# Four rotating PSUM slots for the second expert product in the layer-2 edge loop, shared by the tensor and vector engines

A Trainium2 kernel in raw Bass, reviewed for correctness before it was run.

## The reference

~~~python
import numpy as np
import jax
import jax.numpy as jnp
def _softmax(x, axis=-1):
    return jax.nn.softmax(x, axis=axis)
def _gelu(x):
    return jax.nn.gelu(x, approximate=True)
def _silu(x):
    return jax.nn.silu(x)
def _sigmoid(x):
    return jax.nn.sigmoid(x)
def _layernorm(x, axis=-1, eps=1e-05):
    m = jnp.mean(x, axis=axis, keepdims=True)
    v = jnp.var(x, axis=axis, keepdims=True)
    return (x - m) / jnp.sqrt(v + eps)
def _scatter_add(tgt, idx, src, axis=0):
    return tgt.at[idx].add(src)
def _segment_sum(src, seg, n):
    return jax.ops.segment_sum(src, seg, n)
kernel_name = 'mk_gnn_ffn_d1_gnn_r8_0ffe34'
def setup_inputs(seed: int=0):
    np.random.seed(seed)
    _w = jnp.asarray
    def _rec_inputs():
        import jax
        import jax.numpy as jnp
        _gk = jax.random.key(seed)
        x = -0.0003713 + 1 * jax.random.normal(jax.random.fold_in(_gk, 1), (6250, 256), jnp.float32)
        src = jax.random.randint(jax.random.fold_in(_gk, 2), (100000,), 0, 6250, jnp.int32)
        dst = jnp.minimum((6250 * jax.random.uniform(jax.random.fold_in(_gk, 3), (100000,)) ** 2.0).astype(jnp.int32), 49999)
        _o = jnp.argsort(dst, stable=True)
        src = src[_o]
        dst = dst[_o]
        return (x, src, dst)
    x, src, dst = _rec_inputs()
    def _L0_gnn_setup():
        import jax, jax.numpy as jnp
        import numpy as np
        N = 6250
        E = 100000
        IN = 256
        H = 8
        C = 32
        NEG_SLOPE = 0.2
        LN_EPS = 1e-05
        def _gat_block(x, edge_index, W, att_src, att_dst, bias, ln_scale, ln_bias):
            src, dst = (edge_index[0], edge_index[1])
            h = (x @ W).reshape(N, H, C)
            a_src = jnp.einsum('nhc,hc->nh', h, att_src)
            a_dst = jnp.einsum('nhc,hc->nh', h, att_dst)
            alpha = jax.nn.leaky_relu(a_src[src] + a_dst[dst], NEG_SLOPE)
            amax = jax.ops.segment_max(alpha, dst, num_segments=N)
            amax = jnp.where(jnp.isfinite(amax), amax, 0.0)
            ex = jnp.exp(alpha - amax[dst])
            denom = jax.ops.segment_sum(ex, dst, num_segments=N)
            attn = ex / (denom[dst] + 1e-16)
            msg = h[src] * attn[:, :, None]
            out = jax.ops.segment_sum(msg, dst, num_segments=N)
            out = out.reshape(N, H * C) + bias
            out = out + x
            out = jax.nn.elu(out)
            mu = jnp.mean(out, axis=-1, keepdims=True)
            var = jnp.var(out, axis=-1, keepdims=True)
            return (out - mu) * jax.lax.rsqrt(var + LN_EPS) * ln_scale + ln_bias
        key = jax.random.key(seed)
        ks = jax.random.split(key, 8)
        x = jax.random.normal(ks[0], (N, IN), dtype=jnp.float32)
        edge_index = jax.random.randint(ks[1], (2, E), 0, N, dtype=jnp.int64)
        W = jax.random.normal(ks[2], (IN, H * C), dtype=jnp.float32) / np.sqrt(IN)
        att_src = jax.random.normal(ks[3], (H, C), dtype=jnp.float32) / np.sqrt(C)
        att_dst = jax.random.normal(ks[4], (H, C), dtype=jnp.float32) / np.sqrt(C)
        bias = jnp.zeros((H * C,), dtype=jnp.float32)
        ln_scale = jnp.ones((H * C,), dtype=jnp.float32)
        ln_bias = jnp.zeros((H * C,), dtype=jnp.float32)
        return {'x': x, 'edge_index': edge_index, 'W': W, 'att_src': att_src, 'att_dst': att_dst, 'bias': bias, 'ln_scale': ln_scale, 'ln_bias': ln_bias}
    _L0_gnn_all = _L0_gnn_setup()
    _L0_gnn_in = {k: v for k, v in _L0_gnn_all.items() if k in ('W', 'att_src', 'att_dst', 'bias', 'ln_scale', 'ln_bias')}
    del _L0_gnn_all
    def _L0_ffn_setup():
        import jax, jax.numpy as jnp
        import numpy as np
        B, N, D = (16, 512, 256)
        NUM_EXPERTS, TOP_K, HEADS = (4, 2, 4)
        N_EDGES = 131072
        LN_EPS = 1e-05
        def _layernorm(x, g, b):
            mu = x.mean(-1, keepdims=True)
            var = ((x - mu) ** 2).mean(-1, keepdims=True)
            return (x - mu) * jax.lax.rsqrt(var + LN_EPS) * g + b
        def _forward(x, edge_index, W_gat, att_src, att_dst, b_gat, ln_gamma, ln_beta, W1, b1, W2, b2):
            Bc, Nc, Dc = x.shape
            M = Bc * Nc
            x_flat = x.reshape(M, Dc)
            h = (x_flat @ W_gat).reshape(M, HEADS, NUM_EXPERTS)
            loops = jnp.arange(M, dtype=edge_index.dtype)
            src = jnp.concatenate([edge_index[0], loops])
            dst = jnp.concatenate([edge_index[1], loops])
            a_src = (h * att_src).sum(-1)
            a_dst = (h * att_dst).sum(-1)
            e = jax.nn.leaky_relu(a_src[src] + a_dst[dst], negative_slope=0.2)
            e_max = jax.ops.segment_max(e, dst, num_segments=M)
            ee = jnp.exp(e - e_max[dst])
            denom = jax.ops.segment_sum(ee, dst, num_segments=M)
            alpha = ee / (denom[dst] + 1e-16)
            msg = h[src] * alpha[:, :, None]
            agg = jax.ops.segment_sum(msg, dst, num_segments=M).reshape(M, HEADS * NUM_EXPERTS) + b_gat
            scores = _layernorm(agg, ln_gamma, ln_beta).reshape(M, HEADS, NUM_EXPERTS).mean(1)
            scores = scores.reshape(Bc, Nc, NUM_EXPERTS)
            topk_s, topk_i = jax.lax.top_k(scores, TOP_K)
            w = jax.nn.softmax(topk_s, axis=-1)
            out = jnp.zeros_like(x)
            for ei in range(NUM_EXPERTS):
                g = jnp.where(topk_i == ei, w, 0.0).sum(-1)
                hh = jax.nn.gelu(x @ W1[ei] + b1[ei], approximate=False)
                out = out + g[..., None] * (hh @ W2[ei] + b2[ei])
            return out
        key = jax.random.key(seed)
        ks = jax.random.split(key, 8)
        s = 0.05
        return {'x': jax.random.normal(ks[0], (B, N, D), jnp.float32), 'W_gat': jax.random.normal(ks[1], (D, HEADS * NUM_EXPERTS), jnp.float32) * s, 'att_src': jax.random.normal(ks[2], (HEADS, NUM_EXPERTS), jnp.float32) * s, 'att_dst': jax.random.normal(ks[3], (HEADS, NUM_EXPERTS), jnp.float32) * s, 'b_gat': jnp.zeros((HEADS * NUM_EXPERTS,), jnp.float32), 'ln_gamma': jnp.ones((HEADS * NUM_EXPERTS,), jnp.float32), 'ln_beta': jnp.zeros((HEADS * NUM_EXPERTS,), jnp.float32), 'W1': jax.random.normal(ks[4], (NUM_EXPERTS, D, 2 * D), jnp.float32) * s, 'b1': jnp.zeros((NUM_EXPERTS, 2 * D), jnp.float32), 'W2': jax.random.normal(ks[5], (NUM_EXPERTS, 2 * D, D), jnp.float32) * s, 'b2': jnp.zeros((NUM_EXPERTS, D), jnp.float32), 'edge_index': jax.random.randint(ks[6], (2, N_EDGES), 0, B * N, jnp.int32)}
    _L0_ffn_all = _L0_ffn_setup()
    _L0_ffn_in = {k: v for k, v in _L0_ffn_all.items() if k in ('W_gat', 'att_src', 'att_dst', 'b_gat', 'ln_gamma', 'ln_beta', 'W1', 'b1', 'W2', 'b2', 'edge_index')}
    del _L0_ffn_all
    return {'x': x, 'src': src, 'dst': dst, 'L0_gnn_W': _L0_gnn_in['W'], 'L0_gnn_att_src': _L0_gnn_in['att_src'], 'L0_gnn_att_dst': _L0_gnn_in['att_dst'], 'L0_gnn_bias': _L0_gnn_in['bias'], 'L0_gnn_ln_scale': _L0_gnn_in['ln_scale'], 'L0_gnn_ln_bias': _L0_gnn_in['ln_bias'], 'L0_ffn_W_gat': _L0_ffn_in['W_gat'], 'L0_ffn_att_src': _L0_ffn_in['att_src'], 'L0_ffn_att_dst': _L0_ffn_in['att_dst'], 'L0_ffn_b_gat': _L0_ffn_in['b_gat'], 'L0_ffn_ln_gamma': _L0_ffn_in['ln_gamma'], 'L0_ffn_ln_beta': _L0_ffn_in['ln_beta'], 'L0_ffn_W1': _L0_ffn_in['W1'], 'L0_ffn_b1': _L0_ffn_in['b1'], 'L0_ffn_W2': _L0_ffn_in['W2'], 'L0_ffn_b2': _L0_ffn_in['b2'], 'L0_ffn_edge_index': _L0_ffn_in['edge_index']}
def reference(x, src, dst, L0_gnn_W, L0_gnn_att_src, L0_gnn_att_dst, L0_gnn_bias, L0_gnn_ln_scale, L0_gnn_ln_bias, L0_ffn_W_gat, L0_ffn_att_src, L0_ffn_att_dst, L0_ffn_b_gat, L0_ffn_ln_gamma, L0_ffn_ln_beta, L0_ffn_W1, L0_ffn_b1, L0_ffn_W2, L0_ffn_b2, L0_ffn_edge_index):
    import jax
    import jax.numpy as jnp
    def _L0_gnn_ref(x, edge_index, W, att_src, att_dst, bias, ln_scale, ln_bias):
        import jax, jax.numpy as jnp
        import numpy as np
        N = 6250
        E = 100000
        IN = 256
        H = 8
        C = 32
        NEG_SLOPE = 0.2
        LN_EPS = 1e-05
        def _gat_block(x, edge_index, W, att_src, att_dst, bias, ln_scale, ln_bias):
            src, dst = (edge_index[0], edge_index[1])
            h = (x @ W).reshape(N, H, C)
            a_src = jnp.einsum('nhc,hc->nh', h, att_src)
            a_dst = jnp.einsum('nhc,hc->nh', h, att_dst)
            alpha = jax.nn.leaky_relu(a_src[src] + a_dst[dst], NEG_SLOPE)
            amax = jax.ops.segment_max(alpha, dst, num_segments=N)
            amax = jnp.where(jnp.isfinite(amax), amax, 0.0)
            ex = jnp.exp(alpha - amax[dst])
            denom = jax.ops.segment_sum(ex, dst, num_segments=N)
            attn = ex / (denom[dst] + 1e-16)
            msg = h[src] * attn[:, :, None]
            out = jax.ops.segment_sum(msg, dst, num_segments=N)
            out = out.reshape(N, H * C) + bias
            out = out + x
            out = jax.nn.elu(out)
            mu = jnp.mean(out, axis=-1, keepdims=True)
            var = jnp.var(out, axis=-1, keepdims=True)
            return (out - mu) * jax.lax.rsqrt(var + LN_EPS) * ln_scale + ln_bias
        return _gat_block(x, edge_index, W, att_src, att_dst, bias, ln_scale, ln_bias)
    def _L0_ffn_ref(x, W_gat, att_src, att_dst, b_gat, ln_gamma, ln_beta, W1, b1, W2, b2, edge_index):
        import jax, jax.numpy as jnp
        import numpy as np
        B, N, D = (16, 512, 256)
        NUM_EXPERTS, TOP_K, HEADS = (4, 2, 4)
        N_EDGES = 131072
        LN_EPS = 1e-05
        def _layernorm(x, g, b):
            mu = x.mean(-1, keepdims=True)
            var = ((x - mu) ** 2).mean(-1, keepdims=True)
            return (x - mu) * jax.lax.rsqrt(var + LN_EPS) * g + b
        def _forward(x, edge_index, W_gat, att_src, att_dst, b_gat, ln_gamma, ln_beta, W1, b1, W2, b2):
            Bc, Nc, Dc = x.shape
            M = Bc * Nc
            x_flat = x.reshape(M, Dc)
            h = (x_flat @ W_gat).reshape(M, HEADS, NUM_EXPERTS)
            loops = jnp.arange(M, dtype=edge_index.dtype)
            src = jnp.concatenate([edge_index[0], loops])
            dst = jnp.concatenate([edge_index[1], loops])
            a_src = (h * att_src).sum(-1)
            a_dst = (h * att_dst).sum(-1)
            e = jax.nn.leaky_relu(a_src[src] + a_dst[dst], negative_slope=0.2)
            e_max = jax.ops.segment_max(e, dst, num_segments=M)
            ee = jnp.exp(e - e_max[dst])
            denom = jax.ops.segment_sum(ee, dst, num_segments=M)
            alpha = ee / (denom[dst] + 1e-16)
            msg = h[src] * alpha[:, :, None]
            agg = jax.ops.segment_sum(msg, dst, num_segments=M).reshape(M, HEADS * NUM_EXPERTS) + b_gat
            scores = _layernorm(agg, ln_gamma, ln_beta).reshape(M, HEADS, NUM_EXPERTS).mean(1)
            scores = scores.reshape(Bc, Nc, NUM_EXPERTS)
            topk_s, topk_i = jax.lax.top_k(scores, TOP_K)
            w = jax.nn.softmax(topk_s, axis=-1)
            out = jnp.zeros_like(x)
            for ei in range(NUM_EXPERTS):
                g = jnp.where(topk_i == ei, w, 0.0).sum(-1)
                hh = jax.nn.gelu(x @ W1[ei] + b1[ei], approximate=False)
                out = out + g[..., None] * (hh @ W2[ei] + b2[ei])
            return out
        return _forward(x, edge_index, W_gat, att_src, att_dst, b_gat, ln_gamma, ln_beta, W1, b1, W2, b2)
    edge_index = jnp.stack([src, dst])
    x = x + _L0_gnn_ref(_layernorm(x, axis=-1), edge_index, L0_gnn_W, L0_gnn_att_src, L0_gnn_att_dst, L0_gnn_bias, L0_gnn_ln_scale, L0_gnn_ln_bias)
    x = x + _L0_ffn_ref(_layernorm(x, axis=-1)[None], L0_ffn_W_gat, L0_ffn_att_src, L0_ffn_att_dst, L0_ffn_b_gat, L0_ffn_ln_gamma, L0_ffn_ln_beta, L0_ffn_W1, L0_ffn_b1, L0_ffn_W2, L0_ffn_b2, L0_ffn_edge_index)[0]
    return x
_drawn_inputs = setup_inputs
def setup_inputs(seed=0):
    import zlib
    import numpy as np
    out = dict(_drawn_inputs(seed))
    spreads = {'L0_gnn_bias': (0.0, 0.1),
     'L0_gnn_ln_scale': (1.0, 0.2),
     'L0_gnn_ln_bias': (0.0, 0.1),
     'L0_ffn_b_gat': (0.0, 0.1),
     'L0_ffn_ln_gamma': (1.0, 0.2),
     'L0_ffn_ln_beta': (0.0, 0.1),
     'L0_ffn_b1': (0.0, 0.296),
     'L0_ffn_b2': (0.0, 0.1)}
    factors = {'L0_ffn_att_dst': 3.076}
    for name, (base, spread) in spreads.items():
        noise = np.random.default_rng([zlib.crc32(name.encode()), seed]).standard_normal(out[name].shape)
        drawn = base * np.exp(spread * noise) if base else spread * noise
        out[name] = jnp.asarray(drawn.astype(out[name].dtype))
    for name, factor in factors.items():
        out[name] = (out[name] * factor).astype(out[name].dtype)
    return out
~~~

## The kernel before

This version passed the check below.

Parts that the change does not touch are left out, as marked.

~~~python
import concourse.bass as bass
from concourse import mybir
from contextlib import ExitStack
N = 6250
T = 49
NP = T * 128
D = 256
BLK = 128
CH = 4
NSL = 4
CG = 8
RUN = 7
RING = 6
HB = 512
HC = 344
HW = HC + 50
LAST = N - 1 - 48 * 128
ONE = 2.0 ** 124 * 1024 / 1052
SPREAD = 16.0
PRE2 = 8
LATE = 3
class Tick:
    def __init__(self, sem):
        self.sem, self.n = sem, 0
    def one(self):
        self.n += 1
        return self.sem, 1
    def now(self):
        return self.sem, self.n
class Graph:
    pass
def build(nc, x_d, src_d, dst_d, W_d, as_d, ad_d, bias_d, lns_d, lnb_d, Wg_d, gas_d, gad_d, bg_d, gam_d, bet_d,
# ... lines 33 to 35 left out
    ALU = mybir.AluOpType
    ACT = mybir.ActivationFunctionType
    X = mybir.AxisListType.X
    ctx = ExitStack()
    with ctx:
        def sb(name, shape, dt=f32):
            return ctx.enter_context(nc.sbuf_tensor(name, shape, dt))
        def pb(name, shape, dt=f32):
            return ctx.enter_context(nc.psum_tensor(name, shape, dt))
        def sem(name):
            return ctx.enter_context(nc.semaphore(name))
        def sems(names):
            return [sem(n) for n in names.split()]
        flags = sb("flags", [1, 16], i32)
        g1, g2 = Graph(), Graph()
        g1.n, g1.E, g1.J, g1.H, g1.C = 1, 100000, 782, 8, 32
        g2.n, g2.E, g2.J, g2.H, g2.C = 2, 131072, 1024, 4, 4
        for q in (g1, g2):
# ... lines 54 to 61 left out
            q.table = nc.dram_tensor(f"table{q.n}", (NP, q.P), f32).ap()
            q.asrc = nc.dram_tensor(f"asrc{q.n}", (NP, q.H), f32).ap()
            q.tm_d = nc.dram_tensor(f"tm{q.n}", (2 * q.K * 128,), i16).ap()
# ... lines 65 to 77 left out
        def runs_of(i):
            return range(0 if i == 0 else (CG * i - 1) // RUN + 1, (CG * i + CG - 1) // RUN + 1)
        ROUNDS = NC2 // W2
        home = sb("home", [128, 1664 + 784 + (T + 1) * g2.AR])
# ... lines 82 to 85 left out
        Y_d = nc.dram_tensor("Y", (25, 4, 128, 2 * D), f32).ap()
# ... lines 87 to 103 left out
        gB = sb("gB", [128, 3, 16])
        b2B = sb("b2B", [128, 4, D])
        b1c = sb("b1c", [128, 4, 4])
        iota = sb("iota", [128, 128])
# ... lines 108 to 132 left out
        DR = Sall[:, 2048:3072].bitcast(f16).rearrange("p (s n) -> p s n", s=2)
# ... lines 134 to 143 left out
        dlT_d = nc.dram_tensor("dlT1", (NC1, 128), f16).ap()
# ... lines 145 to 162 left out
        def tmp(i, dt, n=1024):
            ap = big[:, i * 1024:i * 1024 + n]
            return ap.bitcast(dt) if dt != f32 else ap
        def xtmp(i, dt, n=1024):
            ap = x_f[:, i * 1024:i * 1024 + n]
            return ap.bitcast(dt) if dt != f32 else ap
        R1S, R1D = tmp(6, i32, 896), tmp(7, i32, 896)
        dF, dI, dV, okF, sF = tmp(3, f32, 896), tmp(2, i32, 896), tmp(1, f32, 896), tmp(4, f32, 896), tmp(5, f32, 896)
# ... lines 171 to 176 left out
        FIRST, MORE, LAG = 4, 4, 9
        xgroups = [(0, FIRST), (FIRST, 10), (10, 20), (20, 34), (34, T)]
        XEND = [hi - 1 for _, hi in xgroups]
        def stats_by(i):
            return min(FIRST + MORE * (i + 1), T)
        ROOT_AT, FACTOR_AT = [2, 5, 9, 16, 25], [0, 2, 5, 9, 13]
        NB = 8
# ... lines 184 to 199 left out
        CT = [x_f[:, 7680 + 64 * n:7744 + 64 * n].bitcast(f16) for n in range(2)]
# ... lines 201 to 212 left out
        def turn_at(k):
            return 5 * k + 2
        def column(j):
            return j // HB * HB + j % 16 * (HB // 16) + j % HB // 16
        def hot_at(g):
            return 5 * (g // 4) + g % 4 + 3
        hot_bank = pbank[6]
        Gbf = Gb[:, :, :, :].rearrange("p s c r -> p (s c r)")
        W1s = Gbf[:, 0:2048].rearrange("p (w k f) -> p w k f", w=2, k=2)
        W2s = Gbf[:, 2048:4096].rearrange("p (w f d) -> p w f d", w=2, f=4)
        Gt2 = [z.rearrange("p (c r) -> p c r", r=g2.P) for z in (g1.dl[:, 0:512], g1.tab[:, 0:512], early[:, 4096:4608])]
        Mb = [z.bitcast(b16).rearrange("p (c w r) -> p c w r", w=3, c=W2) for z in (g1.tmf[:, 0:960], iota16[:, 128:1088])]
# ... lines 225 to 228 left out
        dlT2_d = nc.dram_tensor("dlT2", (K2 * 128, 128), f16).ap()
        tab3f = g2.dl[:, 0:600].bitcast(b16)
        tabw = g2.dl[:, 600:984].bitcast(b16).rearrange("p (s n) -> p s n", s=2)
        z2 = [z.rearrange("p s c h -> p (s c h)")[:, 0:64].rearrange("p (c h) -> p c h", h=4) for z in (zb, zc)]
        hh = early[:, 0:4096].rearrange("p (s f n) -> p s f n", s=2, f=4)
        Yb = [z.rearrange("p (t d) -> p t d", t=2)
              for z in (idx1f[:, 0:512], idx1f[:, 512:1024], idx1f[:, 1024:1536])]
        NYB = len(Yb)
# ... lines 237 to 239 left out
        whole = [z[:, 1536 * n:1536 * n + 1536] for z, n in ((early, 0), (early, 1), (Gbf, 0), (Gbf, 1), (early, 2))]
        b2f = b2B[:, :, :].rearrange("p e d -> p (e d)")
        pieces = [Gbf[:, 3072:3584], Gbf[:, 3584:4096], g1.dl[:, 0:512], g1.tab[:, 0:512]]
        pieces += [STb[:, 512 * n:512 * n + 512] for n in range(2)] + [g2.dl[:, 512 * n:512 * n + 512] for n in range(2)]
        pieces += [g1.tmf[:, 0:1024].bitcast(f32), iota16[:, 0:1024].bitcast(f32), b2f[:, 0:512], b2f[:, 512:1024]]
        pieces += [idx1f[:, 512 * n:512 * n + 512] for n in range(3)]
        NW, NY = len(whole), len(whole) + len(pieces) // 3
        def Y_at(n, ei):
            if ei == 3:
                return xT[:, 2 * n:2 * n + 2, 0:D]
            k = n % NY
            z = whole[k][:, 512 * ei:512 * ei + 512] if k < NW else pieces[3 * (k - NW) + ei]
            return z.rearrange("p (t d) -> p t d", t=2)
        def wait_y(e, n):
            k = n % NY
            e.wait_ge(v_y, len(downs))
            e.wait_ge(l_y2[k], (16 if k < NW else 48) * (n // NY + 1) + y_base[k])
        farS, farD = xtmp(2, i32, 896), xtmp(3, i32, 896)
# ... lines 258 to 274 left out
        def outs(n):
            return min(8 * (n + 1 - len([k for k in pe_pairs if k <= n])), 4 * (T - len(pe_tiles)))
        def wait_read(e, n):
            if n in pe_pairs:
# ... lines 279 to 310 left out
        l_w1, l_y = sems("l_w10 l_w11"), sems("l_y0 l_y1 l_y2")
        p_up, a_gel, p_dn, v_y = sems("p_up a_gel p_dn v_y")
        s_sc, a_sc, v_out, l_o = sems("s_sc a_sc v_out l_o")
        l_yr = sems("l_yr0 l_yr1 l_yr2 l_yr3 l_yr4 l_yr5")
# ... lines 315 to 319 left out
        left_d = nc.dram_tensor("left2", (128, J2), i16).ap()
        def sort_order():
            yield 2000, [("keys",)]
            for b in range(T):
                yield 500, [("cmask", b)]
            for n in range(4):
                yield 3000, [("offsets", n)]
            yield 6000, [("map",)]
            for w in range(2):
                yield 1500, [("row", w)]
            for b in range(T + 1):
                yield 2000, ([("pmask", b)] if b < T else []) + ([("pick", b - 1)] if b else [])
            yield 4000, [("left",)]
            for n in range(7):
                yield 4500, [("fields", n)]
            for n in range(9):
                yield 3300, [("codes", n)]
            yield 3000, [("lanes",)]
            for j in range(2 * HB + 8):
                ops = [("place", j - 8)] if j >= 8 else []
                if j < 2 * HB:
                    ops += [("turn", j // 16)] if j % 16 == 0 else [("hot", j // 4)] if j % 4 == 2 else []
                if 6 <= j < 2 * HB + 6:
                    ops.append(("onehots", j - 6))
                yield 400, ops
                if j == HB + 7:
                    for n in range(4):
                        yield 3000, [("decode", 0, n)]
            for n in range(4):
                yield 3000, [("decode", 1, n)]
        sort_steps, due, spent = [], [], 0
        for cost, step in sort_order():
            sort_steps.append(step)
            due.append(spent)
            spent += cost
        FILL1 = (NG1 - 5) * CG
        sort_slots = [[] for _ in range(FILL1 + 1)]
        for step, t in zip(sort_steps, due):
            sort_slots[min(t * FILL1 // spent, FILL1)].extend(step)
        LATE_FOLD = 34
        LEFT_AT = next(n for n, ops in enumerate(sort_slots) if ("left",) in ops) // CG
        def sort_at(n):
            return sort_slots[n] if n < len(sort_slots) else []
        def ffn_order():
            def up(bi):
                for f in range(4):
                    if groups[blk[bi][1]][1] == 4:
                        yield [("up", bi, f, 0)]
                        yield [("up", bi, f, 1)]
                    else:
                        yield [("up", bi, f, 0), ("up", bi, f, 1)]
            def down(bi):
                for j in range(groups[blk[bi][1]][1]):
                    yield [("down", bi, j)]
            yield from up(0)
            for bi in range(len(blk)):
                ups, dns = list(up(bi + 1)) if bi + 1 < len(blk) else [], list(down(bi))
                while ups or dns:
                    yield from ups[0:2] + dns[0:1]
                    ups, dns = ups[2:], dns[1:]
                if blk[bi][1] == 12 and blk[bi][0] + 2 < 4:
                    yield [("weights", blk[bi][0] + 2)]
        ffn_steps = list(ffn_order())
        NFILL2 = 4 * CH * ROUNDS
        taken = [PRE2 + n * (len(ffn_steps) - PRE2) // NFILL2 for n in range(NFILL2 + 1)]
        taken += [len(ffn_steps)] * (2 * 4 * CH)
        def ffn_at(n):
            return [op for s in ffn_steps[taken[n]:taken[n + 1]] for op in s] if n >= 0 else []
        downs = {}
        for bi, (_, gi) in enumerate(blk):
            for j in range(groups[gi][1]):
                downs[(bi, j)] = len(downs)
        last_down = {bi: downs[(bi, groups[gi][1] - 1)] for bi, (_, gi) in enumerate(blk)}
        stores, slot_of = {}, {}
        ny = 0
        for (bi, j), n in downs.items():
            if blk[bi][0] == 3:
                continue
            slot_of[n] = ny
            if j % 2 or groups[blk[bi][1]][1] == 1:
                stores[n] = ny % NYB
                ny += 1
        y_end = [16 * len([1 for s in stores.values() if s == k]) for k in range(NYB)]
        def sp_ffn(sp, op):
            if op[0] == "weights":
                ei = op[1]
                s = ei % 2
                if ei >= 2:
                    sp.wait_ge(p_up, 4 * 13 * (ei - 1))
                sp.dma_start(W1s[:, s, :, :], W1_d[ei].rearrange("(k p) f -> p k f", p=128)).then_inc(l_w1[s], 16)
                if ei >= 2:
                    sp.wait_ge(p_dn, last_down[13 * (ei - 1) - 1] + 1)
                sp.dma_start(W2s[:, s, :, :], W2_d[ei].rearrange("(f p) d -> p f d", p=128)).then_inc(l_w1[s], 16)
            if op[0] == "down":
                _, bi, j = op
                n = downs[(bi, j)]
                if n in stores:
                    ei, gi = blk[bi]
                    t0, nt = groups[gi]
                    ti, k, sl = t0 + j, (1 if nt == 1 else 2), stores[n]
                    sp.wait_ge(v_y, n + 1)
                    sp.dma_start(Y_d[ti // 2, ei, :, 0:k * D], Yb[sl][:, 0:k, :].rearrange("p t d -> p (t d)")).then_inc(l_y[sl], 16)
        def sp_rows2(sp, m, n, base):
            r = n - 2 * base
            if r >= 2:
                sp.wait_ge(m["v_st"], r - 1)
            sp.dma_start(DR2[:, n % 2, :], dlT2_d[8 * n:8 * n + 8, :].rearrange("c n -> (c n)").partition_broadcast(128)).then_inc(
                m["l_dr"][n % 2], 16)
        def sp_edges2(sp, m, lo, hi, base, fill):
            nf = 0
            sp_rows2(sp, m, 2 * lo, base)
            sp_rows2(sp, m, 2 * lo + 1, base)
            for i in range(lo, hi + 2):
                for u in range(4):
                    if u in (1, 2) and i + 1 < hi:
                        sp_rows2(sp, m, 2 * i + 1 + u, base)
                    for k in range(CH):
                        if fill:
                            for op in ffn_at(nf):
                                sp_ffn(sp, op)
                            nf += 1
        def sp_runs(sp, buf, ap, done):
            for lo, hi in ((0, 96), (96, FULL1)):
                sp.dma_start(buf[lo:hi, :], ap[lo * 896:hi * 896].rearrange("(p j) -> p j", j=896)).then_inc(done, 16)
            sp.dma_start(buf[FULL1:FULL1 + 1, 0:g1.E - 896 * FULL1], ap[896 * FULL1:g1.E].rearrange("(p j) -> p j", p=1)).then_inc(done, 16)
        def sp_far_peaks(sp):
            reg = sp.alloc_register("sp_farp")
            sp.wait_ge(s_flag, 2)
            sp.load([reg], flags[0:1, 1:2])
            with sp.If_ne(reg, 0):
                sp.wait_ge(s_farp, 1)
                sp_runs(sp, farD, dst_d, l_farp)
                sp_runs(sp, farS, src_d, l_farp)
            sp.free_register(reg)
        def sp_far(sp):
            reg = sp.alloc_register("sp_far")
# ... lines 456 to 463 left out
        def sync_program(sp):
# ... lines 465 to 479 left out
            for i in range(T):
# ... lines 481 to 495 left out
                if i == 17:
                    sp.dma_start(b2B[:, :, :].rearrange("p e d -> p (e d)"), b2_d.rearrange("e d -> (e d)").partition_broadcast(128),
                                 **slow).then_inc(l_w, 16)
            sp_far_peaks(sp)
# ... lines 500 to 560 left out
            for n in range(NY):
                if n == NW - 1:
                    sp.wait_ge(main2["p_sm"], DONE2)
                    sp.wait_ge(v_y, len(downs))
                if n == NY - 1:
                    sp.wait_ge(v_mg, 1)
# ... lines 567 to 724 left out
        def a_ffn(a, op):
            if op[0] == "up" and op[3] == 1:
# ... lines 727 to 730 left out
                if bi >= 2:
                    a.wait_ge(p_dn, last_down[bi - 2] + 1)
                a.activation(hh[:, bi % 2, f, 0:nt * 128], pbank[b][:, 0:nt * 128], ACT.Gelu,
                             bias=b1c[:, ei, f:f + 1]).then_inc(a_gel, 1)
        def a_edges2(a, m, lo, hi, base, fill, tag):
# ... lines 736 to 912 left out
        GE = [7, 15, 23, 31, 39, 45, 48]
        LASTG = len(GE) - 1
        GL = [0] + [e + 1 for e in GE[:-1]]
        def group_of(i):
            return next(g for g, e in enumerate(GE) if i <= e)
        def mid_order():
            vo, ao, po, go = [], [], [], []
            ready2, ready3, l_next, t_next, f_next, x_next, b_next = -1, -1, 0, 0, 0, 0, 0
            late, late2, late3 = [], [], []
            for k in range(200):
# ... lines 923 to 967 left out
                if x_next == T and all(x[0] < k for x in late):
                    return vo, ao, po, go
        B3 = 2 * (3 + 3 + 2 + 2)
        mid_v, mid_a, mid_p, mid_g = mid_order()
        v_at, a_at, p_at, g_at = ({op: n + 1 for n, op in enumerate(o)} for o in (mid_v, mid_a, mid_p, mid_g))
        def mid_A(i):
            return pbank[5 + i % 2][:, 0:256]
        def mid_B(i):
            return pbank[(7, 4)[i % 2]][:, 0:256]
        def mid_F(g):
            return pbank[2 + g % 2][:, 0:24 * (GE[g] - GL[g] + 1)].rearrange("p (t c) -> p t c", c=24)
        def p_features(pe, q, Wx, i, m):
            M = q.F + 2 * q.H
# ... lines 981 to 1004 left out
        def p_peaks(pe, q, n):
            H = q.H
# ... lines 1007 to 1010 left out
        def peak_views(q):
            H = q.H
            return (Sb[:, 0, 1, 0:1], Sb[:, 0, 1, 8:8 + H],
                    (x_f[:, 1024:] if q.n == 1 else early)[:, 0:q.NCH * H].rearrange("p (c h) -> p c h", h=H), Sb[:, 1, 0, :],
                    Sb[:, 2:4, :, :].rearrange("p s c n -> p (s c n)")[:, 0:H * 128].rearrange("p (h n) -> p h n", n=128))
        def p_true_peaks(pe, q, flagged, ready):
            H = q.H
# ... lines 1018 to 1123 left out
        def p_sort(pe, op):
            if op[0] == "cmask":
                b = op[1]
                pe.wait_ge(v_mk, b + 1)
                for h in range(2):
                    t = pe.matmul(pbank[5 + h][:, :], Z16[:, 48 - b:176 - b], msk[b % 3][:, HB * h:HB * h + HB], start=b == 0, stop=b == T - 1)
                t.then_inc(p_mk, 1)
            if op == ("offsets", 0):
                pe.wait_ge(s_dg, 1)
                pe.matmul(pbank[7][:, 0:2 * T], ones[:, :], dg.rearrange("p w b -> p (w b)"), start=True, stop=True).then_inc(p_tot2, 1)
            if op[0] == "map":
                p_map_row(pe, g2, s_tm2, 1, (5, 6))
            if op[0] == "pmask":
                b = op[1]
                pe.wait_ge(v_mk, T + b + 1)
                if b == 0:
                    pe.wait_ge(s_base, 1)
                    pe.wait_ge(s_map2, 4)
                for h in range(2):
                    n = 2 * b + h
                    if n >= 3:
                        pe.wait_ge(v_pk, n - 2)
                    pe.matmul(pbank[5 + n % 3][:, :], tri16, msk[(T + b) % 3][:, HB * h:HB * h + HB], start=True, stop=False)
                    pe.matmul(pbank[5 + n % 3][:, :], selq[:, b:b + 1].broadcast_to([128, 128]), base16[:, HB * h:HB * h + HB],
                              start=False, stop=True).then_inc(p_ps, 1)
            if op == ("codes", 8):
                pe.wait_ge(s_lane, 1)
                pe.matmul(pbank[7][:, 0:128], laneT.rearrange("p b j -> p (b j)"), ident16[:, :], start=True, stop=True).then_inc(p_hot, 1)
            if op[0] == "turn":
                k = op[1]
                if k == 0:
                    pe.wait_ge(s_lane, 2)
                else:
                    pe.wait_ge(a_av, turn_at(k) - 2)
                pe.matmul(hot_bank[:, 0:128], C16[k // 32][:, k % 32:8 * HB:HB // 16], ident16[:, :],
                          start=True, stop=True).then_inc(p_hot, 1)
            if op[0] == "hot":
                g = op[1]
                pe.wait_ge(a_av, hot_at(g) - 2)
                pe.matmul(hot_bank[:, :], CT[g // 4 % 2], lanes[:, g % 4 * 512:g % 4 * 512 + 512], start=True, stop=True).then_inc(
                    p_hot, 1)
            if op[0] == "place":
                j = op[1]
                n, w = j % NB, j // HB
                A = Av[j // 4 % 4][:, j % 4 * 128:j % 4 * 128 + 128]
                pe.wait_ge(v_bv, j + 1)
                pe.wait_ge(a_av, hot_at(j // 4) - 1)
                pe.matmul(pbank[5 + 2 * w][:, 0:HW], A, Bv[n], start=j % HB == 0, stop=j % HB == HB - 1).then_inc(p_pl, 1)
        def p_ffn(pe, op):
            if op[0] == "up":
                _, bi, f, k = op
                ei, gi = blk[bi]
                t0, nt = groups[gi]
                n, w, b = 4 * bi + f, ei % 2, 5 + (4 * bi + f) % 2
                if k == 0:
                    if f == 0 and gi == 0:
                        pe.wait_ge(l_w1[w], 32 * (ei // 2 + 1))
                    if n >= 2:
                        pe.wait_ge(a_gel, n - 1)
                t = pe.matmul(pbank[b][:, 0:nt * 128], W1s[:, w, k, f * 128:f * 128 + 128],
                              xT[:, t0:t0 + nt, k * 128:k * 128 + 128], start=k == 0, stop=k == 1)
                if k == 1:
                    t.then_inc(p_up, 1)
            if op[0] == "down":
                _, bi, j = op
                ei, gi = blk[bi]
                n, w = downs[(bi, j)], ei % 2
                b = (4, 7)[n % 2]
                if n >= 2:
                    pe.wait_ge(v_y, n - 1)
                for f in range(4):
                    if j == 0:
                        pe.wait_ge(a_gel, 4 * bi + f + 1)
                    t = pe.matmul(pbank[b][:, 0:D], hh[:, bi % 2, f, j * 128:j * 128 + 128], W2s[:, w, f, :], start=f == 0, stop=f == 3)
                t.then_inc(p_dn, 1)
        def p_edges2(pe, m, lo, hi, base, fill):
            nf = 0
            def lookups(n):
                i, u = divmod(n, 4)
                r = i - base
                pe.wait_ge(m["a_tw"], n - 4 * base + 1)
                pe.wait_ge(m["v_st"], 2 * r + u // 2 + 1)
                if r >= 2:
                    pe.wait_ge(m["v_z"], 4 * (r - 2) + 1)
                for k in range(u * CH, u * CH + CH):
                    t = pe.matmul(pbank[i % 2][:, 24 * k:24 * k + 24], ST2[:, k // 8, k % 8, :], tabw[:, i % 2, 24 * k:24 * k + 24],
                                  start=True, stop=True)
                t.then_inc(m["p_ad"], 1)
            for i in range(lo, hi + 2):
                for u in range(4):
                    for k in range(CH):
                        c = (i - 2) * W2 + u * CH + k
                        if c >= lo * W2:
                            rc = c - base * W2
                            if u == 0 and k == 0:
                                pe.wait_ge(m["v_ms"], 6 * (i - 2 - base) + 6)
                            if k == 0:
                                pe.wait_ge(m["v_oh"], 4 * (i - 2 - base) + u + 1)
                            if rc >= 16 and rc % 8 == 0:
                                pe.wait_ge(m["v_wh"], rc // 8 - 1)
                            pe.matmul(pbank[2 + c // 8 % 2][:, c % 8 * 60:c % 8 * 60 + 60], S2[:, i % 2, u * CH + k, :],
                                      Mb[i % 2][:, u * CH + k, :, :], start=True, stop=True).then_inc(m["p_sm"], 1)
                        if k == 0 and u >= 2 and i < hi:
                            lookups(4 * i + 2 * u - 4)
                            lookups(4 * i + 2 * u - 3)
                        if fill:
                            for op in ffn_at(nf):
                                p_ffn(pe, op)
                            nf += 1
        def tensor_program(pe):
            pe.wait_ge(s_c, 10)
            for i in range(T + 2):
                p_features(pe, g1, Wx1, i, i)
                if i == 1:
                    pe.wait_ge(s_fold, 1)
                    for k in range(2):
                        t = pe.matmul(pbank[7][:, 0:272], ones[:, :], Wx1[:, k, :], start=k == 0, stop=k == 1)
                    t.then_inc(p_cm, 1)
                if i == 30:
                    pe.wait_ge(s_cnt, 1)
                    pe.matmul(pbank[7][:, 128:129], ones[:, :], small[:, 0:1], start=True, stop=True)
                    pe.matmul(pbank[7][:, 0:128], dF[:, 0:1].broadcast_to([128, 128]), ident[:, :], start=True, stop=True).then_inc(p_tot, 1)
                if i == 44:
                    pe.wait_ge(s_map, 1)
                    for k in range(RUN):
                        t = pe.transpose(pbank[5 + k // 4][:, k % 4 * 128:k % 4 * 128 + 128], sF[:, 128 * k:128 * k + 128], ident[:, :])
                        if k in (3, RUN - 1):
                            t.then_inc(p_map, 1)
            pe.wait_ge(a_td, T)
            p_peaks(pe, g1, 0)
            p_far_peaks(pe)
            for i in range(NG1 + 2):
                if 1 <= i <= NG1:
                    pe.wait_ge(v_oT, i)
                    if i >= 2:
                        pe.wait_ge(a_w32, i - 1)
                    for k in range(CG):
                        t = pe.transpose(pbank[0][:, :].bitcast(b16)[:, k * 128:k * 128 + 128], ST1[:, (i - 1) % 2, k, :], ident16[:, :])
                    t.then_inc(p_tp, 1)
                for k in range(CG):
                    c = (i - 2) * CG + k
# ... lines 1265 to 1346 left out
        def vector_program(v):
# ... lines 1348 to 1601 left out
            def bc16(ap):
                return ap.unsqueeze(1).broadcast_to([128, T, 16])
            def col(ap, n):
                return ap.unsqueeze(2).broadcast_to([128, T, n])
            def heads(ap):
                return ap.rearrange("p t (h c) -> p t h c", c=4)
            r1, m1, ct = late_r1, late_m1, late_ct
            v.tensor_scalar(r1, acc2[:, 0:T, 16:20], 1e-16, None, ALU.add).then_inc(*c.one())
# ... lines 1610 to 1742 left out
        def shift_table(v, c, q, n):
            H = q.H
# ... lines 1745 to 1765 left out
        def finish_shift(v, c, q):
            H = q.H
# ... lines 1768 to 1785 left out
        def v_true_peaks(v, q, own):
            H = q.H
# ... lines 1788 to 2053 left out
        def v_sort(v, c, op, tile_counts):
# ... lines 2055 to 2261 left out
            if op[0] == "decode":
                w, step = op[1], op[2]
                R, E, M, L, A, Q = (t.bitcast(i32) for t in dcd)
                Ef, Mf, Lf, Af, Qf = dcd[1], dcd[2], dcd[3], dcd[4], dcd[5]
                if step == 0:
                    v.wait_ge(p_pl, HB * (w + 1))
                    v.tensor_copy(dcd[0], pbank[5 + 2 * w][:, 0:HC]).then_inc(*c.one())
                    once = pbank[5 + 2 * w][:, HC:HC + T]
                    if w == 0:
                        v.tensor_scalar(repeats[:, :], once, ONE, None, ALU.mult).then_inc(*c.one())
                    else:
                        v.scalar_tensor_tensor(repeats[:, :], once, ONE, repeats[:, :], ALU.mult, ALU.add).then_inc(*c.one())
                    v.wait_ge(*c.now())
                    for o, n, m in ((E, 23, 255), (M, 13, 255), (L, 5, 255), (A, 21, 3)):
                        v.tensor_scalar(o, R, n, m, ALU.logical_shift_right, ALU.bitwise_and).then_inc(*c.one())
                    v.wait_ge(*c.now())
                if step == 1:
                    v.tensor_scalar(R, R, 31, 1, ALU.logical_shift_right, ALU.bitwise_and).then_inc(*c.one())
                    v.tensor_scalar(Qf, L, 0.0, None, ALU.is_gt).then_inc(*c.one())
                    v.tensor_tensor(Lf, M, L, ALU.add).then_inc(*c.one())
                    v.wait_ge(*c.now())
                    v.tensor_scalar(Lf, Lf, -1.0, 256.0, ALU.mult, ALU.add).then_inc(*c.one())
                    v.wait_ge(*c.now())
                    v.tensor_tensor(Lf, Lf, Qf, ALU.mult).then_inc(*c.one())
                    v.wait_ge(*c.now())
                    v.tensor_tensor(M, M, Lf, ALU.add).then_inc(*c.one())
                    v.wait_ge(*c.now())
                    v.tensor_scalar(M, M, -28.0, None, ALU.add).then_inc(*c.one())
                    v.wait_ge(*c.now())
                if step == 2:
                    v.tensor_scalar(L, M, 7, None, ALU.bitwise_and).then_inc(*c.one())
                    v.wait_ge(*c.now())
                    v.tensor_scalar(M, M, 3, None, ALU.arith_shift_right).then_inc(*c.one())
                    v.scalar_tensor_tensor(Lf, A, 8.0, L, ALU.mult, ALU.add).then_inc(*c.one())
                    v.wait_ge(*c.now())
                    v.scalar_tensor_tensor(Lf, R, 32.0, Lf, ALU.mult, ALU.add).then_inc(*c.one())
                    v.tensor_scalar(Af, E, 0.0, 512.0, ALU.is_equal, ALU.mult).then_inc(*c.one())
                    v.wait_ge(*c.now())
                    v.scalar_tensor_tensor(Lf, Qf, 64.0, Lf, ALU.mult, ALU.add).then_inc(*c.one())
                    v.scalar_tensor_tensor(Mf, E, 25.0, M, ALU.mult, ALU.add).then_inc(*c.one())
                    v.wait_ge(*c.now())
                if step == 3:
                    if w == 0:
                        o = slice(0, HC)
                    else:
                        reg = v.alloc_register("v_half")
                        v.load([reg], flags[0:1, 15:16])
                        o = bass.ds(v.snap(reg, min_val=0, max_val=HC), HC)
                        v.free_register(reg)
                    v.tensor_tensor(Lf, Lf, Af, ALU.add).then_inc(*c.one())
                    v.wait_ge(*c.now())
                    v.tensor_scalar(g2.idx[:, o], Mf, -75.0, 0.0, ALU.add, ALU.max).then_inc(*c.one())
                    v.tensor_copy(g2.dl[:, o], Lf).then_inc(*c.one())
                    v.tensor_copy(g2.dl16[:, o], Lf).then_inc(s_idx2, 1)
                    v.wait_ge(*c.now())
                    v.wait_ge(s_idx2, w + 1)
                    if w == 1:
                        v.sem_inc(s_ready, 1)
        def v_ffn(v, op):
            if op[0] == "down":
                _, bi, j = op
                ei = blk[bi][0]
                n = downs[(bi, j)]
                v.wait_ge(p_dn, n + 1)
                if ei == 3:
                    out = xT[:, groups[blk[bi][1]][0] + j, 0:D]
                else:
                    sl = slot_of[n] % NYB
                    if slot_of[n] >= NYB:
                        v.wait_ge(l_y[sl], 16 * (slot_of[n] // NYB))
                    out = Yb[sl][:, j % 2, :]
                v.tensor_tensor(out, pbank[(4, 7)[n % 2]][:, 0:D], b2B[:, ei, :], ALU.add).then_inc(v_y, 1)
        def v_edges2(v, m, lo, hi, base, fill, tag, c0):
            regs = [v.alloc_register(f"dvr{tag}_{k}") for k in range(8)]
            nf = 0
            def onehot(n):
                i, u = divmod(n, 4)
                r = n - 4 * base
                if r >= 8:
                    v.wait_ge(m["p_sm"], (r - 8) * CH + CH)
                v.tensor_tensor(S2[:, i % 2, u * CH:u * CH + CH, :], iota16[:, 0:128].unsqueeze(1).broadcast_to([128, CH, 128]),
                                g2.dl16[:, n * CH:n * CH + CH].unsqueeze(2).broadcast_to([128, CH, 128]),
                                ALU.is_equal).then_inc(m["v_oh"], 1)
            def rows(i, h):
                r = 2 * (i - base) + h
                v.wait_ge(m["l_dr"][h], 16 * (i - base + 1))
                if r >= 2:
                    v.wait_ge(m["p_ad"], 2 * (r - 2) + 2)
                v.tensor_scalar(ST2[:, h, :, :].rearrange("p c n -> p (c n)"), DR2[:, h, :], pidx[:, 0:1], None,
                                ALU.is_equal).then_inc(m["v_st"], 1)
            def score(i):
                r, G, z = i - base, Gt2[i % 3], z2[i % 2]
                v.wait_ge(m["p_ad"], 4 * r + 4)
                v.tensor_reduce(ad2, pbank[i % 2][:, 0:W2 * 24].rearrange("p (c w h) -> p c h w", w=3, h=8), X, ALU.add).then_inc(m["v_z"], 1)
                v.wait_ge(m["v_z"], 4 * r + 1)
                v.wait_ge(m["l_g"][i % 3], 16 * W2 * (len([k for k in range(base, i + 1) if k % 3 == i % 3])))
                if r >= 2:
                    v.wait_ge(m["a_ex"], r - 1)
                v.tensor_tensor(z, G[:, :, 16:20], ad2[:, :, 0:4], ALU.add).then_inc(m["v_z"], 1)
                v.wait_ge(m["v_z"], 4 * r + 2)
                v.scalar_tensor_tensor(z, z, 0.2, z, ALU.mult, ALU.max).then_inc(m["v_z"], 1)
                v.wait_ge(m["v_z"], 4 * r + 3)
                v.tensor_tensor(z, z, ad2[:, :, 4:8], ALU.subtract).then_inc(m["v_z"], 1)
            def messages(i):
                r, G = i - base, Gt2[i % 3]
                hv = G[:, :, 0:16].rearrange("p c (h k) -> p c h k", k=4)
                G = G[:, :, 0:20]
                parts = [Mb[i % 2][:, :, w, :] for w in range(3)]
                v.wait_ge(m["a_ex"], r + 1)
                v.tensor_tensor(hv, hv, G[:, :, 16:20].unsqueeze(3).broadcast_to([128, W2, 4, 4]), ALU.mult).then_inc(m["v_ms"], 1)
                v.wait_ge(m["v_ms"], 6 * r + 1)
                if r >= 2:
                    v.wait_ge(m["p_sm"], W2 * (r - 1))
                v.tensor_copy(parts[0], G).then_inc(m["v_ms"], 1)
                v.wait_ge(m["v_ms"], 6 * r + 2)
                v.tensor_tensor(G, G, parts[0], ALU.subtract).then_inc(m["v_ms"], 1)
                v.wait_ge(m["v_ms"], 6 * r + 3)
                v.tensor_copy(parts[1], G).then_inc(m["v_ms"], 1)
                v.wait_ge(m["v_ms"], 6 * r + 4)
                v.tensor_tensor(G, G, parts[1], ALU.subtract).then_inc(m["v_ms"], 1)
                v.wait_ge(m["v_ms"], 6 * r + 5)
                v.tensor_copy(parts[2], G).then_inc(m["v_ms"], 1)
            def whole(n):
                v.wait_ge(m["p_sm"], 8 * (n - 2 * base) + 8)
                v.tensor_reduce(sums2[n % 2], pbank[2 + n % 2][:, 0:480].rearrange("p (c w r) -> p c r w", w=3, r=20), X,
                                ALU.add).then_inc(m["v_wh"], 1)
            def add(c):
                rc = c - base * W2
                rg = 4 * (c // CH % 2)
                if c % CH == 0:
                    v.load(regs[rg:rg + 4], g2.tm[0:1, c:c + CH])
                if rc % 8 == 0:
                    v.wait_ge(m["v_wh"], rc // 8 + 1)
                if rc:
                    v.wait_ge(m["v_ad"], rc - (c > two))
                o = (other if c >= two and c % 2 else acc2f)[:, bass.ds(v.snap(regs[rg + c % CH], min_val=0, max_val=T * g2.AR), 20)]
                v.tensor_tensor(o, o, sums2[c // 8 % 2][:, c % 8, :], ALU.add).then_inc(m["v_ad"], 1)
            two = (hi - 4) * W2
            v.wait_ge(s_map2, 4)
# ... lines 2401 to 2457 left out
_INS = ['x', 'src', 'dst', 'L0_gnn_W', 'L0_gnn_att_src', 'L0_gnn_att_dst', 'L0_gnn_bias', 'L0_gnn_ln_scale',
        'L0_gnn_ln_bias', 'L0_ffn_W_gat', 'L0_ffn_att_src', 'L0_ffn_att_dst', 'L0_ffn_b_gat', 'L0_ffn_ln_gamma',
        'L0_ffn_ln_beta', 'L0_ffn_W1', 'L0_ffn_b1', 'L0_ffn_W2', 'L0_ffn_b2', 'L0_ffn_edge_index']
def kernel(**inputs):
# ... lines 2462 to 2467 left out
    for name in _INS:
        a = _np.ascontiguousarray(inputs[name])
        arrays[f"in_{name}_dram"] = a
        args.append(nc.dram_tensor(f"in_{name}_dram", a.shape, _mybir.dt.from_np(a.dtype), kind="ExternalInput").ap())
    args.append(nc.dram_tensor("out_0_dram", (N, D), _mybir.dt.float32, kind="ExternalOutput").ap())
    build(nc, *args)
    r = _run(nc, [arrays], core_ids=[0])
    return r.results[0]["out_0_dram"]
~~~

## The change

The down products of the expert FFN each need only 256 fp32 columns, yet each took a whole PSUM bank, so TensorE could be at most two products ahead of VectorE. The change places four products in banks 4 and 7, two halves per bank, through a helper `down_at(n)` that both engines use. TensorE now waits for the product four back instead of two back, which should remove stalls between the FFN filler and the edge work.

~~~diff
--- before.py
+++ after.py
@@ -384,8 +384,10 @@
         taken = [PRE2 + n * (len(ffn_steps) - PRE2) // NFILL2 for n in range(NFILL2 + 1)]
         taken += [len(ffn_steps)] * (2 * 4 * CH)
         def ffn_at(n):
             return [op for s in ffn_steps[taken[n]:taken[n + 1]] for op in s] if n >= 0 else []
+        def down_at(n):
+            return pbank[(4, 7)[n % 2]][:, n // 2 % 2 * D:n // 2 % 2 * D + D]
         downs = {}
         for bi, (_, gi) in enumerate(blk):
             for j in range(groups[gi][1]):
                 downs[(bi, j)] = len(downs)
@@ -1187,15 +1189,14 @@
             if op[0] == "down":
                 _, bi, j = op
                 ei, gi = blk[bi]
                 n, w = downs[(bi, j)], ei % 2
-                b = (4, 7)[n % 2]
-                if n >= 2:
-                    pe.wait_ge(v_y, n - 1)
+                if n >= 4:
+                    pe.wait_ge(v_y, n - 3)
                 for f in range(4):
                     if j == 0:
                         pe.wait_ge(a_gel, 4 * bi + f + 1)
-                    t = pe.matmul(pbank[b][:, 0:D], hh[:, bi % 2, f, j * 128:j * 128 + 128], W2s[:, w, f, :], start=f == 0, stop=f == 3)
+                    t = pe.matmul(down_at(n), hh[:, bi % 2, f, j * 128:j * 128 + 128], W2s[:, w, f, :], start=f == 0, stop=f == 3)
                 t.then_inc(p_dn, 1)
         def p_edges2(pe, m, lo, hi, base, fill):
             nf = 0
             def lookups(n):
@@ -2329,9 +2330,9 @@
                     sl = slot_of[n] % NYB
                     if slot_of[n] >= NYB:
                         v.wait_ge(l_y[sl], 16 * (slot_of[n] // NYB))
                     out = Yb[sl][:, j % 2, :]
-                v.tensor_tensor(out, pbank[(4, 7)[n % 2]][:, 0:D], b2B[:, ei, :], ALU.add).then_inc(v_y, 1)
+                v.tensor_tensor(out, down_at(n), b2B[:, ei, :], ALU.add).then_inc(v_y, 1)
         def v_edges2(v, m, lo, hi, base, fill, tag, c0):
             regs = [v.alloc_register(f"dvr{tag}_{k}") for k in range(8)]
             nf = 0
             def onehot(n):
~~~

## The check

The check is the build for the chip, then a run in the instruction-level simulator with its race detector on. The run must end, and the outputs must be finite and agree with the reference within bounds. The ways it can end:

A. it passes
B. a data race: two accesses to the same memory (SBUF, PSUM or DRAM) that nothing orders, a PSUM bank conflict among them
C. a semaphore race: a wait that different increments can meet, or an increment or clear that is not ordered with a wait and can change what the wait sees
D. deadlock or hang: instructions wait on each other for ever, whether the build finds the cycle, the simulator stops, or the run times out
E. NaN or inf turns up in an output or on the way
F. wrong values: finite, but they differ from the reference by more than the check allows
G. a read of memory that was never written or still holds another tile's data, or an access out of bounds
H. the build refuses the kernel: no space, an operand or instruction that the hardware rules do not allow, or a check of the builder such as low-precision accumulation
I. the chip stops the program with an error

## The review, before the run

**Slot map.** `down_at(n)` gives n=0 bank 4 columns 0:256, n=1 bank 7 columns 0:256, n=2 bank 4 columns 256:512, n=3 bank 7 columns 256:512. n=4 returns to n=0's bytes. The slice ends at 512 fp32, exactly one 2 KiB bank. Writer and reader use the same helper with the same `n = downs[(bi, j)]`. Shapes agree: 128 by 256 for the matmul output, for `b2B[:, ei, :]` and for `out`.

**Byte reuse.** The writer waits `pe.wait_ge(v_y, n - 3)` for n >= 4. VectorE increments `v_y` once per down in index order, so that value means reads 0..n-4 are done. Slot n-4 is the latest earlier user of the same bytes. Safe.

**Bank reuse.** This place deserves the least trust. The old wait, `v_y >= n - 1`, meant read n-2 was done, and n-2 was the previous user of the same bank. The new wait leaves reads n-3, n-2 and n-1 open, and n-2 is in the same bank as n.

With numbers: down 2 writes bank 4 columns 256:512 with no `v_y` wait at all. The `v.tensor_tensor(out, down_at(n), ...)` for n=0 may then be reading bank 4 columns 0:256 on all 128 partitions. For n=6 the wait is `v_y >= 3`, which covers reads 0..2, while read 4 in bank 4 stays open. The Trainium skill's PSUM page says a TensorE write and a VectorE read in one bank and quadrant collide even at disjoint columns.

**Can another semaphore order the pair?**
- `p_dn` orders matmul n before read n, not read n-2 before matmul n.
- The up path waits on `a_gel`. ScalarE's own waits there are on `p_up` and, for `bi >= 2`, on `p_dn`, both raised by TensorE, so they carry nothing from the VectorE read.
- In the first round `p_edges2` has no sums yet (`c >= lo * W2` is false), so it issues no `v_ms`, `v_oh` or `v_wh` wait.
- The lookups wait for `a_tw` and `v_st`. `a_tw` follows ScalarE's copies, `v_st` follows other VectorE work, and they are not tied to `v_y`.
- Later, `v_oh` and `v_ms` concern round i-2, so TensorE may still run ahead of VectorE's FFN filler.

`ffn_order` puts about two up steps between downs, so TensorE reaches down n+2 only a few filler slots after down n. If `LATE = 3` delays VectorE's filler, as the name suggests, the gap shrinks further. VectorE's filler call is not shown. No shown line orders read n-2 before matmul n.

The shown code elsewhere respects whole banks. The map transposes signal once per bank, and lookups and sums rotate whole banks behind `v_z` and `v_wh`.

**Accumulation bits.** `start=f == 0` clears the whole bank's written bits, including those of the sibling half. TensorE issues all four f matmuls of a down together, so the sibling group is already closed, and clearing bits does not change data. Values are safe.

**Other buffers.**
- `Yb` is still guarded by `l_y`, and the stores by `v_y >= n + 1`.
- `hh` reuse is guarded by `p_dn` against `last_down[bi - 2] + 1`.
- The `W2s` reload is guarded by `p_dn`.
- For expert 3, VectorE writes `xT` after `p_dn`, which follows that group's up matmuls in TensorE order.

**Counts and hang.** There are 4 × 49 = 196 downs, one `p_dn` and one `v_y` each. The new wait is weaker than the old one, so it adds no cycle. `wait_y` still waits for `len(downs)`.

**First use of the upper halves.** Sort placement used bank 7 up to column 394. The middle stage reused that bank before the FFN starts, and its ordering lines are not shown. This is a small residual risk.

**Numerics.** Arithmetic and rounding are unchanged.

The forecast turns on whether the detector treats a shared bank as a conflict. The check names PSUM bank conflicts, and these accesses are unordered.

Chances: A 0.28, B 0.63, C 0.01, D 0.01, E 0.01, F 0.02, G 0.02, H 0.01, I 0.01.

Forecast: B

## The result

The version failed with a data race.

~~~text
PsumBankConflict: PSUM bank conflict (core 0): PE WRITE(pb4) and the earlier DVE READ(pb4) both use PSUM bank 4, partitions 0-31, and nothing orders them: the earlier instruction is DVE instruction #3139 and engine PE is only synchronized with DVE instructions through #3137. Two engines may not access one 2048-byte PSUM bank within the same 32-partition quadrant at the same time, reads included and whether or not their bytes overlap (here partitions 0-127 on DVE and 0-127 on PE): the bank is one single-ported RAM per partition and the hardware does not arbitrate. On trn2 the NEFF runs to completion and NRT reports TRAINIUM_NC_ERROR_TYPE_PSUM_COLLISION (NRT_EXEC_COMPLETED_WITH_ERR, code 1004), a colliding read can return corrupted data and a colliding Activation or DVE write is mostly dropped; measured for every pairing of a PE write, an Activation read or write and a DVE read or write in one block, clean across quadrants and across banks. Order the two with a semaphore wait, or put them on different banks. (neuron-cc's scheduler fences such pairs, in a pass concourse does not run; Tile serializes the accesses to each PSUM bank.)
Prior Instruction I-19184 : DVE TensorTensor wait:S[p_dn]>=1 out=[dt.float32@home_set:[[3648, 128], [1, 256]]] in=[dt.float32@pb4_set:[[512, 128], [1, 256]], dt.float32@b2B_set:[[1024, 128], [1, 256]]] op=AluOpType.add  update:S[v_y]++1
Current Instruction I-38228 :  PE Matmult out=[dt.float32@pb4_set+256:[[512, 128], [1, 256]]] in=[dt.float32@Gb_set+2048:[[4224, 128], [1, 256]], dt.float32@early_set+256:[[4608, 128], [1, 128]]] start_tensor_calc=True stop_tensor_calc=False tile_size=(128, 128) tile_position=(0, 0) 
~~~

## The repair

A later version passed the same check. Against the failing version:

~~~diff
--- before.py
+++ after.py
@@ -379,20 +379,18 @@
                     ups, dns = ups[2:], dns[1:]
                 if blk[bi][1] == 12 and blk[bi][0] + 2 < 4:
                     yield [("weights", blk[bi][0] + 2)]
         ffn_steps = list(ffn_order())
         NFILL2 = 4 * CH * ROUNDS
         taken = [PRE2 + n * (len(ffn_steps) - PRE2) // NFILL2 for n in range(NFILL2 + 1)]
         taken += [len(ffn_steps)] * (2 * 4 * CH)
         def ffn_at(n):
             return [op for s in ffn_steps[taken[n]:taken[n + 1]] for op in s] if n >= 0 else []
-        def down_at(n):
-            return pbank[(4, 7)[n % 2]][:, n // 2 % 2 * D:n // 2 % 2 * D + D]
         downs = {}
         for bi, (_, gi) in enumerate(blk):
             for j in range(groups[gi][1]):
                 downs[(bi, j)] = len(downs)
         last_down = {bi: downs[(bi, groups[gi][1] - 1)] for bi, (_, gi) in enumerate(blk)}
         stores, slot_of = {}, {}
         ny = 0
         for (bi, j), n in downs.items():
             if blk[bi][0] == 3:
@@ -1184,34 +1182,40 @@
                         pe.wait_ge(a_gel, n - 1)
                 t = pe.matmul(pbank[b][:, 0:nt * 128], W1s[:, w, k, f * 128:f * 128 + 128],
                               xT[:, t0:t0 + nt, k * 128:k * 128 + 128], start=k == 0, stop=k == 1)
                 if k == 1:
                     t.then_inc(p_up, 1)
             if op[0] == "down":
                 _, bi, j = op
                 ei, gi = blk[bi]
                 n, w = downs[(bi, j)], ei % 2
-                if n >= 4:
-                    pe.wait_ge(v_y, n - 3)
+                b = (4, 7)[n % 2]
+                if n >= 2:
+                    pe.wait_ge(v_y, n - 1)
                 for f in range(4):
                     if j == 0:
                         pe.wait_ge(a_gel, 4 * bi + f + 1)
-                    t = pe.matmul(down_at(n), hh[:, bi % 2, f, j * 128:j * 128 + 128], W2s[:, w, f, :], start=f == 0, stop=f == 3)
+                    t = pe.matmul(pbank[b][:, 0:D], hh[:, bi % 2, f, j * 128:j * 128 + 128], W2s[:, w, f, :], start=f == 0, stop=f == 3)
                 t.then_inc(p_dn, 1)
+        def p_turn_over(pe, bank, n):
+            for k in range(n):
+                pe.matmul(bank[:, 384:512], ident[:, :], ones[:, :], start=True, stop=True)
         def p_edges2(pe, m, lo, hi, base, fill):
             nf = 0
             def lookups(n):
                 i, u = divmod(n, 4)
                 r = i - base
+                if r >= 2:
+                    pe.wait_ge(m["v_z"], 4 * (r - 2) + 1)
+                if u in (0, 2):
+                    p_turn_over(pe, pbank[i % 2], 5)
                 pe.wait_ge(m["a_tw"], n - 4 * base + 1)
                 pe.wait_ge(m["v_st"], 2 * r + u // 2 + 1)
-                if r >= 2:
-                    pe.wait_ge(m["v_z"], 4 * (r - 2) + 1)
                 for k in range(u * CH, u * CH + CH):
                     t = pe.matmul(pbank[i % 2][:, 24 * k:24 * k + 24], ST2[:, k // 8, k % 8, :], tabw[:, i % 2, 24 * k:24 * k + 24],
                                   start=True, stop=True)
                 t.then_inc(m["p_ad"], 1)
             for i in range(lo, hi + 2):
                 for u in range(4):
                     for k in range(CH):
                         c = (i - 2) * W2 + u * CH + k
                         if c >= lo * W2:
@@ -2325,19 +2329,19 @@
                 n = downs[(bi, j)]
                 v.wait_ge(p_dn, n + 1)
                 if ei == 3:
                     out = xT[:, groups[blk[bi][1]][0] + j, 0:D]
                 else:
                     sl = slot_of[n] % NYB
                     if slot_of[n] >= NYB:
                         v.wait_ge(l_y[sl], 16 * (slot_of[n] // NYB))
                     out = Yb[sl][:, j % 2, :]
-                v.tensor_tensor(out, down_at(n), b2B[:, ei, :], ALU.add).then_inc(v_y, 1)
+                v.tensor_tensor(out, pbank[(4, 7)[n % 2]][:, 0:D], b2B[:, ei, :], ALU.add).then_inc(v_y, 1)
         def v_edges2(v, m, lo, hi, base, fill, tag, c0):
             regs = [v.alloc_register(f"dvr{tag}_{k}") for k in range(8)]
             nf = 0
             def onehot(n):
                 i, u = divmod(n, 4)
                 r = n - 4 * base
                 if r >= 8:
                     v.wait_ge(m["p_sm"], (r - 8) * CH + CH)
                 v.tensor_tensor(S2[:, i % 2, u * CH:u * CH + CH, :], iota16[:, 0:128].unsqueeze(1).broadcast_to([128, CH, 128]),
~~~

## Which parts matter

Each of these was run through the same check:

- only the part of the repair at lines 1193 to 1194 (from `if n >= 4:`) of the failing version: passed the check
- only the part of the repair at lines 2334 to 2334 (from `v.tensor_tensor(out, down_at(n), b2B[:, ei, :], ALU.add).then_inc(v_y,`) of the failing version: failed with a data race, as before

## Why

**The fault.** The weaker wait is the fault, and the new layout is what made it look safe. `return pbank[(4, 7)[n % 2]][:, n // 2 % 2 * D:n // 2 % 2 * D + D]` puts downs n and n+2 in two halves of one bank. `if n >= 4:` with `pe.wait_ge(v_y, n - 3)` makes TensorE wait only for the read of n-4, the last user of the same bytes. Bytes are protected, banks are not: the read of n-2 in the same bank is left open.

**The trip.** VectorE waits `v.wait_ge(p_dn, n + 1)` before each read, and the message shows `wait:S[p_dn]>=1`, so the earlier read is n=0. It reads columns 0:256 of bank 4.

The matmul writes `pb4_set+256` with `start_tensor_calc=True`, so it is the f=0 matmul of a down with n % 4 == 2. It must be n=2. Any n >= 6 comes in TensorE order after n=4, whose wait `v_y >= 1` already covers read 0. The operand offsets agree: `W2s` starts at column 2048 of `Gbf`, and column 256 of `hh` is slot 0, f=0, j=2.

For n=2 the test `n >= 4` is false, so there is no `v_y` wait at all. `p_dn` runs from TensorE to VectorE and cannot hold TensorE back. Other waits on VectorE order TensorE only through DVE instruction #3137, and the read is #3139. Before the change, n=2 waited for `v_y >= 1`, which is exactly this read.

**What the repair does.** The restored lines `if n >= 2:` and `pe.wait_ge(v_y, n - 1)` remove the fault. The value n-1 means reads 0 to n-2 are done, so every earlier down's read of the bank that n writes has finished. The only earlier down's read that can still be open, n-1, is in the other bank. The increment sits on the reading `tensor_tensor` itself, so this is a real order and not a silenced check.

The runs of parts decide it. The wait lines alone, with `down_at` still used for both the write and the read, passed. The half-bank layout is therefore harmless once the wait is back, though its extra depth can no longer be used. Returning only the read in `v_ffn` to `pbank[(4, 7)[n % 2]][:, 0:D]` failed with a data race as before, since it changes columns and adds no order. By the code, that variant would also read other columns than TensorE writes wherever n % 4 is 2 or 3, but the run reports only the race.

Removing `down_at` goes with restoring the old layout and is not needed for the pass. `p_turn_over`, its call, and the moved `v_z` wait in `lookups` act on `pbank[i % 2]`, banks 0 and 1. They have nothing to do with this fault, as the passing run without them shows.

**Not settled.** The message gives one pair. By the code, n=3 against the read of n=1 in bank 7 has the same gap, but no report shows it. Which VectorE instruction is #3137 is not shown. Whether four slots in four separate banks would keep the wait on n-4 and pass is not run, and nothing shown says two more banks are free.

## On a chip

It can do harm on a chip whenever the two accesses overlap in time. The Trainium skill's PSUM page reports that a TensorE write and a VectorE read overlapping in one bank and quadrant raise `PSUM_COLLISION` even at disjoint columns, that the run ends with status 1004, and that the colliding read mostly returns wrong data; the tool message says much the same. Whether this read and this matmul would overlap on a chip is not shown.

## The review in hindsight

The review was right in letter, bank and trip. The deciding step was to separate byte reuse from bank reuse: "The new wait leaves reads n-3, n-2 and n-1 open, and n-2 is in the same bank as n." It then worked this out as down 2 writing the upper half of bank 4 while the read of n=0 is open, which is the pair the tool named.

One argument is looser than it should be. The review sets the lookup waits aside because they "are not tied to `v_y`". A wait on the increment of any VectorE compute instruction placed after the read in VectorE's order would also have covered it. What matters is where that increment stands relative to the read, and the tool put the last synchronised instruction only two before it. The lines that would settle that position are among those left out, and the review says the filler call is not shown.

The 0.28 left on a pass rested on whether the detector counts a shared bank as a conflict. The check's own list already names "a PSUM bank conflict among them", as the review itself noted.

## What to carry to other kernels

When a change packs more PSUM slots into the same banks, count reuse by bank and 32-partition quadrant, not by bytes. The producer's wait must cover the last access, read or write, by another engine to every slot in that bank and quadrant, so halving the slot size does not by itself allow a deeper pipeline. Check the first trips separately, because a guard such as `if n >= 4` leaves the earliest bank sharing with no wait at all.
